# A change to a kernel

A Trainium2 kernel in raw Bass. Each change is traced through the code before it is run; then its result is given, and at the end why.

## The inputs

The reference program's inputs, by name, type and shape:

~~~text
x: float32 [1250, 512]
src: int32 [41250]
dst: int32 [41250]
edge_attr_512: float32 [41250, 512]
L0_gnn_virt_h: float32 [1, 512]
L0_gnn_virt_edge_index: int32 [2, 1]
L0_gnn_Wq: float32 [512, 512]
L0_gnn_Wk: float32 [512, 512]
L0_gnn_Wv: float32 [512, 512]
L0_gnn_bn_gamma: float32 [512]
L0_gnn_bn_beta: float32 [512]
L0_mix_w_qkv: float32 [512, 1536]
L0_mix_w_out: float32 [512, 512]
L0_mix_b_out: float32 [512]
L0_ffn_gate_w: float32 [8, 512]
L0_ffn_w1: float32 [8, 512, 128]
L0_ffn_b1: float32 [8, 128]
L0_ffn_w2: float32 [8, 128, 512]
L0_ffn_b2: float32 [8, 512]
L0_ffn_sw1: float32 [512, 512]
L0_ffn_sb1: float32 [512]
L0_ffn_sw2: float32 [512, 512]
L0_ffn_sb2: float32 [512]
L1_gnn_Wm: float32 [512, 512]
L1_gnn_bm: float32 [512]
L1_gnn_Wu: float32 [512, 1024]
L1_gnn_bu: float32 [512]
L1_gnn_gamma: float32 [512]
L1_gnn_beta: float32 [512]
L1_mix_qkv_w: float32 [1536, 512]
L1_mix_qkv_b: float32 [1536]
L1_mix_out_w: float32 [512, 512]
L1_mix_out_b: float32 [512]
L1_mix_ln_gamma: float32 [512]
L1_mix_ln_beta: float32 [512]
L1_ffn_attn_w: float32 [512, 1]
L1_ffn_attn_b: float32 [1]
L1_ffn_gate_w: float32 [512, 8]
L1_ffn_gate_b: float32 [8]
L1_ffn_w1: float32 [8, 512, 256]
L1_ffn_b1: float32 [8, 256]
L1_ffn_w2: float32 [8, 256, 512]
L1_ffn_b2: float32 [8, 512]
~~~

## The kernel

This version passes the check below. Parts that the changes do not touch are left out, as marked.

~~~python
import concourse.bass as bass
from concourse import mybir
from contextlib import ExitStack
import numpy as np
F32 = mybir.dt.float32
F32R = mybir.dt.float32r
BF16 = mybir.dt.bfloat16
FP16 = mybir.dt.float16
I32 = mybir.dt.int32
U32 = mybir.dt.uint32
U16 = mybir.dt.uint16
ALU = mybir.AluOpType
ACT = mybir.ActivationFunctionType
AX = mybir.AxisListType
ds = bass.ds
N = 1250
D = 512
E = 41250
H = 8
DH = D // H
P = 125
NT = N // P
NP = NT // 2
KT = D // 128
EC = 128
GC = 6
# ... lines 27 to 33 stand in the diff
        self.nc, self.ctx = nc, ctx
        self.banks = ctx.enter_context(nc.psum_tensor("banks", [128, 8, 512], F32))
        self.sems = []
    def sem(self, name):
        self.sems.append(self.nc.alloc_semaphore(name=name))
        return self.sems[-1]
    def clear(self):
        self.nc.clear_and_free_semaphores(self.sems)
        self.nc.all_engine_barrier()
# ... lines 43 to 284 stand in the diff
        for dram, hi, lo in pieces:
            rows = min(max(1, STAGE // hi.shape[-1]), hi.shape[1])
            self.pieces += [((dram, r, rows), hi[:, r:r + rows], lo[:, r:r + rows])
                            for r in range(0, hi.shape[1], rows)] if len(hi.shape) == 3 else [((dram, 0, 0), hi, lo)]
        self.stage = sb(f"{name}_stage", [128, stages, STAGE], F32)
        self.s_in = [k.sem(f"s_{name}_w_in{b}") for b in range(stages)]
        self.s_hi = k.sem(f"s_{name}_w_hi")
        self.s_lo = k.sem(f"s_{name}_w_lo")
    def view(self, n):
        hi = self.pieces[n][1]
        rows, size = hi.shape[0], hi.free_size()
        flat = self.stage[:rows, n % self.stages, 0:size]
        return flat if len(hi.shape) == 2 else flat.rearrange("p (a b) -> p a b", b=hi.shape[-1])
    def load(self, sp, *chosen, first=0, last=None):
        for n, ((dram, r, rows), _, _) in list(enumerate(self.pieces))[first:last]:
            if n >= self.stages:
                sp.wait_ge(self.s_lo, n - self.stages + 1)
# ... lines 302 to 306 left out
    def high(self, act):
        for n, (_, hi, _) in enumerate(self.pieces):
            act.wait_ge(self.s_in[n % self.stages], 16 * (n // self.stages + 1))
            act.copy(hi, self.view(n)).then_inc(self.s_hi, 1)
    def low(self, dve):
        for n, (_, hi, lo) in enumerate(self.pieces):
            dve.wait_ge(self.s_hi, n + 1)
            dve.tensor_tensor(lo, self.view(n), hi.bitcast(F32), ALU.subtract).then_inc(self.s_lo, 1)
    def split(self, pool):
        for n, (_, hi, lo) in enumerate(self.pieces):
            pool.wait_ge(self.s_in[n % self.stages], 16 * (n // self.stages + 1))
            pool.tensor_copy(hi, self.view(n)).then_inc(self.s_hi, 1)
            pool.wait_ge(self.s_hi, n + 1)
            pool.tensor_tensor(lo, self.view(n), hi.bitcast(F32), ALU.subtract).then_inc(self.s_lo, 1)
    def wait(self, pe, pieces=None):
        pe.wait_ge(self.s_lo, pieces or len(self.pieces))
def product(pe, out, lhs, rhs, at, terms, first=True, last=True):
    n = 0
    for term in terms:
        for a, b in ((0, 0), (0, 1), (1, 0)):
            l, r = at(lhs[a], rhs[b], term)
            n += 1
            ins = pe.matmul(out, l, r, start=first and n == 1, stop=last and n == 3 * len(terms))
    return ins
class Normed:
    def __init__(self, k, sb, name, x, mean, rstd, ident, bank, affine=None):
        self.k, self.x, self.mean, self.rstd, self.ident, self.bank = k, x, mean, rstd, ident, bank
        self.affine = affine
        self.xn = sb(f"{name}_xn", [P, 2, D], F32)
        self.hi = sb(f"{name}_hi", [128, KT, 2, P], F32R)
        self.lo = sb(f"{name}_lo", [128, KT, 2, P], F32R)
# ... lines 338 to 340 left out
        self.s_hi = k.sem(f"s_{name}_hi")
        self.s_lo = k.sem(f"s_{name}_lo")
# ... lines 343 to 368 left out
    def high(self, act, i, used=None, value=0, step=0, halves=(0, 1)):
        for h in halves:
            act.wait_ge(self.s_xt, 2 * i + h + 1)
            if used is not None:
                act.wait_ge(used, value + step * h)
            act.copy(self.hi[:, :, h, :], self.psum(h)).then_inc(self.s_hi, 1)
    def low(self, dve, i):
        for h in range(2):
            dve.wait_ge(self.s_xt, 2 * i + h + 1)
            dve.wait_ge(self.s_hi, 2 * i + h + 1)
            dve.tensor_tensor(self.lo[:, :, h, :], self.psum(h), self.hi[:, :, h, :].bitcast(F32),
                              ALU.subtract).then_inc(self.s_lo, 1)
    def wait(self, pe, i):
        pe.wait_ge(self.s_lo, 2 * i + 2)
# ... lines 383 to 386 left out
def chain(eng, sem, start=0):
    n = [start]
    def link(ins):
        n[0] += 1
        ins.then_inc(sem, 1)
        eng.wait_ge(sem, n[0])
    return link
class Stats:
    def __init__(self, k, sb, name, x, mean, rstd, again=None):
        self.x, self.mean, self.rstd, self.again = x, mean, rstd, again
        self.stats = sb(f"{name}_stats", [P, NT, k.nc.vector.BN_STATS_DIM], F32)
        self.mv = sb(f"{name}_mv", [P, NT, 2], F32)
        self.var = sb(f"{name}_var", [P, 2, NT], F32)
        self.s_bn = k.sem(f"s_{name}_bn")
# ... lines 401 to 403 left out
    def tile(self, dve, t, landed=None):
        if landed is not None:
            dve.wait_ge(landed, t * 16 + 16)
        dve.bn_stats(flat(self.stats, t), flat(self.x, t)).then_inc(self.s_bn, 1)
# ... lines 408 to 410 left out
    def finish(self, dve):
        mean, rstd, again, mv, var = self.mean, self.rstd, self.again, self.mv, self.var
        dve.wait_ge(self.s_bn, NT)
        for t in range(NT):
            dve.bn_aggr(mv[:, t, :], self.stats[:, t, :]).then_inc(self.s_ag, 1)
        dve.wait_ge(self.s_ag, NT)
        link = chain(dve, self.s_st)
# ... lines 418 to 428 left out
    def root(self, act):
        act.wait_ge(self.s_st, 2)
        act.activation(self.var[:, 1, :], self.var[:, 0, :], ACT.Sqrt).then_inc(self.s_sq, 1)
        if self.again is not None:
            act.wait_ge(self.s_st, 6)
            act.activation(self.var[:, 1, :], self.var[:, 0, :], ACT.Sqrt).then_inc(self.s_sq, 1)
def attention_phase(k, x, y, mean, rstd, counts, counts_d, ident, Wq, Wk, Wv):
    nc = k.nc
    banks = k.banks
    with ExitStack() as ctx:
        def sb(name, shape, dt):
            return ctx.enter_context(nc.sbuf_tensor(name, shape, dt))
# ... lines 441 to 443 left out
        with ExitStack() as inner:
# ... lines 445 to 464 left out
            def _(sp):
                w.load(sp)
                late.load(sp)
                sp.dma_start(counts_d.rearrange("t p a d -> p t a d"), counts[:, :, :, :]).then_inc(s_stc, 16)
                sp.wait_ge(s_stc, 16)
            @block.gpsimd
            def _(pool):
                pool.memset(vs[:, :, :, DH:DH + 1], 1.0).then_inc(s_one, 1)
                late.split(pool)
            @block.tensor
            def _(pe):
                xt.transposes(pe, 0)
                w.wait(pe, len(w.pieces) // 2)
                with pe.Fori(0, NP) as i:
                    xt.wait(pe, i)
                    xt.transposes(pe, i + 1)
                    for a in range(4):
                        pe.wait_ge(s_kl, 4 * i + a + 1)
                        product(pe, banks[:, 2 + a % 2, 0:2 * P], wk, xt.parts(), feature_tile(a),
                                range(KT)).then_inc(s_kp, 1)
                    w.wait(pe)
                    for h in range(2):
                        pe.wait_ge(s_vc, 2 * i + h + 1)
                        ins = product(pe, banks[:P, 4 + h, :], xt.parts(), wv, half_of(h), range(KT))
                        ins.then_inc(s_vp, 1)
# ... lines 490 to 548 left out
        block = ctx.enter_context(nc.Block())
# ... lines 550 to 644 left out
        def _(dve):
# ... lines 646 to 655 left out
            def divide(i, q):
                dve.wait_ge(s_ot, H * i + HG * (q + 1))
                out = banks[:P, 0:2, 0:HG * (DH + 1)].rearrange("p g (h d) -> p g h d", d=DH + 1)
                first = 6 * (2 * i + q)
# ... lines 660 to 681 left out
            with dve.Fori(0, NP) as i:
                clip(i, 0)
                for n in range(NU):
# ... lines 685 to 689 left out
                    cnt = counts[:, ds(2 * i, 2), 2 * u:2 * u + 2, :].rearrange("p g j d -> p j g d")
# ... lines 691 to 708 left out
def mix_phase(k, name, x, y, mean, rstd, ident, mask_in, head_cols, head_rows, wqkv, qkv_b, q_cols, wout, out_b, affine=None, base=None,
              norm=None):
    nc, banks = k.nc, k.banks
    with ExitStack() as ctx:
        def sb(nm, shape, dt):
            return ctx.enter_context(nc.sbuf_tensor(f"{name}_{nm}", shape, dt))
        def sem(nm):
            return k.sem(f"s_{name}_{nm}")
# ... lines 717 to 726 left out
        with ExitStack() as inner:
# ... lines 728 to 739 left out
            stats = Stats(k, sbi, f"{name}s", x, base[0], base[1], again=rstd) if base else None
# ... lines 741 to 757 left out
            s_one, s_f, s_w, s_wh = sem("one"), sem("f"), sem("w"), sem("wh")
# ... lines 759 to 792 left out
            def _(pool):
                pool.memset(ones[:, :], 1.0).then_inc(s_one, 1)
                late.split(pool)
                if norm:
                    pool.sem_inc(s_ba, 1)
                    pool.memset(sums_sq[:, :], 0.0).then_inc(s_ba, 1)
                    with pool.Fori(0, NP) as i:
                        for h in range(2):
                            pool.wait_ge(s_ba, 2 * i + h + 2)
                            pool.wait_ge(s_bs, 2 * i + h + 1)
                            pool.tensor_tensor(sums_sq[:, :], sums_sq[:, :], sq[:, h, :], ALU.add).then_inc(s_ba, 1)
            @block.tensor
            def _(pe):
# ... lines 806 to 828 left out
                def sums(i):
                    for h in range(2):
                        pe.wait_ge(s_kl, 2 * i + h + 1)
                        pe.wait_ge(s_vl, 2 * i + h + 3)
                        for j in range(KT):
                            c = slice(128 * j, 128 * (j + 1))
                            for a, b in ((vh, kh), (vh, kl), (vl, kh)):
                                pe.matmul(banks[:, 6, c], a[:, h, c], b[:, h, c], start=False, stop=False,
                                          skip_group_check=True)
# ... lines 838 to 856 left out
            def _(act):
# ... lines 858 to 861 left out
                with act.Fori(0, NP) as i:
                    for h in range(2):
                        if bias:
                            act.wait_ge(s_kb, 2 * i + h + 1)
                            src = kb[:, h, :]
                        else:
                            act.wait_ge(s_kp, 2 * i + h + 1)
                            src = banks[:P, 2 + h, :]
# ... lines 870 to 973 left out
        block = ctx.enter_context(nc.Block())
        def tile(a, t):
            return a[:, ds(t, 1), :].rearrange("p a f -> p (a f)")
# ... lines 977 to 1117 left out
def flat(a, t):
    return a[:, ds(t, 1), :].rearrange("p a f -> p (a f)")
def plain(a, b, c):
    return a[:, c, :], b[:, c, :]
def experts_phase(k, x, mean, rstd, ident, sel, gate_w, w1, sw1, w2, sw2, b1_cols, b2_rows):
    nc, banks = k.nc, k.banks
    EX, FT = 8, 12
    with ExitStack() as ctx:
        def sb(nm, shape, dt):
            return ctx.enter_context(nc.sbuf_tensor(f"moe_{nm}", shape, dt))
        def sem(nm):
            return k.sem(f"s_moe_{nm}")
        v1 = [sb(f"v1{a}", [128, KT, 1024], F32R) for a in range(2)]
# ... lines 1131 to 1145 left out
        stats = Stats(k, sb, "st1", x, mean, rstd)
# ... lines 1147 to 1159 left out
        s_ct = sem("ct")
# ... lines 1161 to 1168 left out
        block = ctx.enter_context(nc.Block())
# ... lines 1170 to 1172 left out
        def _(sp):
            sp.dma_start(b1[:, :], b1_cols).then_inc(s_bl, 16)
            sp.dma_start(hp[0:EX, :, :].rearrange("p a b -> p (a b)"), sel[:, 0:4 * P]).then_inc(s_bl, 16)
            sp.dma_start(hr[0:EX, :, :].rearrange("p a b -> p (a b)"), sel[:, 4 * P:8 * P]).then_inc(s_bl, 16)
            sp.dma_start(g1[0:EX, 0:2, :, :].rearrange("p a b c -> p (a b c)")[:, 0:EX * 128 - 8 * P],
                         sel[:, 8 * P:EX * 128]).then_inc(s_bl, 16)
            w.load(sp)
            late.load(sp)
        @block.gpsimd
        def _(pool):
            pool.iota(iota8[:, :], [[1, EX]], base=0, channel_multiplier=0,
                      allow_small_or_imprecise_dtypes=True).then_inc(s_c0, 1)
            late.split(pool)
# ... lines 1186 to 1273 left out
                def link(ins):
                    n[0] += 1
                    ins.then_inc(s_gs, 1)
                    dve.wait_ge(s_gs, LINKS * i + n[0])
# ... lines 1278 to 1327 left out
def graph_phase(k, x, y, mean, rstd, ident, deg, counts_d, esum_d, wm, wu, bias_rows, gamma, beta):
    nc, banks = k.nc, k.banks
    with ExitStack() as ctx:
        def sb(nm, shape, dt):
            return ctx.enter_context(nc.sbuf_tensor(f"gn_{nm}", shape, dt))
        def sem(nm):
            return k.sem(f"s_gn_{nm}")
# ... lines 1335 to 1348 left out
        at = [sb(f"at{a}", [128, KT, 2, P], F32R) for a in range(2)]
# ... lines 1350 to 1353 left out
        stats = sb("stats", [P, NT, nc.vector.BN_STATS_DIM], F32)
# ... lines 1355 to 1364 left out
        s_at = sem("at")
# ... lines 1366 to 1373 left out
        block = ctx.enter_context(nc.Block())
# ... lines 1375 to 1400 left out
        def _(pool):
            late.split(pool)
            pool.wait_ge(s_row, 32)
            with pool.Fori(0, NT) as t:
                pool.tensor_tensor(flat(y, t), flat(y, t), row[:, 1, :], ALU.add).then_inc(s_yb, 1)
        @block.tensor
        def _(pe):
# ... lines 1408 to 1424 left out
            with pe.Fori(0, NP) as i:
# ... lines 1426 to 1448 left out
                for h in range(2):
                    out = banks[:P, 4 + h, :]
                    product(pe, out, xt.parts(), wus, half_of(h), range(KT), last=False)
                    product(pe, out, mt, wus, lambda a, b, c: (a[:, c, h, :], b[:, KT + c, :]), range(KT), first=False,
                            last=False)
# ... lines 1454 to 1491 left out
        def _(dve):
# ... lines 1493 to 1565 left out
            for t in range(NT):
                dve.bn_aggr(mv[:, t, :], stats[:, t, :]).then_inc(s_bs, 1)
# ... lines 1568 to 1584 left out
def pooled_phase(k, x, mean, rstd, ident, attn_w, attn_b, gate_w, gate_b, w1, b1_cols, w2, b2, out):
    nc, banks = k.nc, k.banks
    EX, HT, TOP = 8, 2, 2
    with ExitStack() as ctx:
        def sb(nm, shape, dt):
            return ctx.enter_context(nc.sbuf_tensor(f"po_{nm}", shape, dt))
        def sem(nm):
            return k.sem(f"s_po_{nm}")
# ... lines 1593 to 1595 left out
        with ExitStack() as inner:
# ... lines 1597 to 1615 left out
            stats = Stats(k, sbi, "st3", x, mean, rstd)
            s_in, s_c, s_x, s_m, s_w, s_s = sem("in"), sem("c"), sem("x"), sem("m"), sem("w"), sem("s")
            s_pa, s_se = sem("pa"), sem("se")
            s_all, s_e, s_pl, s_gl, s_ge, s_gb = sem("all"), sem("e"), sem("pl"), sem("gl"), sem("ge"), sem("gb")
            block = inner.enter_context(nc.Block())
            @block.sync
            def _(sp):
                sp.dma_start(aw[:, :], attn_w.partition_broadcast(P)).then_inc(s_in, 16)
                sp.dma_start(ab[:, :], attn_b.partition_broadcast(P)).then_inc(s_in, 16)
                sp.dma_start(gw[:, :, :], gate_w.rearrange("(c p) e -> p c e", p=128)).then_inc(s_in, 16)
                sp.dma_start(gb[:, :], gate_b.partition_broadcast(1)).then_inc(s_in, 16)
            @block.gpsimd
            def _(pool):
                pool.memset(ones[:, :], 1.0)
                pool.iota(iota8[:, :], [[1, EX]], base=0, channel_multiplier=0,
                          allow_small_or_imprecise_dtypes=True).then_inc(s_c, 1)
                pool.wait_ge(s_in, 64)
                for t in range(NT):
                    pool.wait_ge(s_x, t + 1)
                    if t >= 2:
                        pool.wait_ge(s_w, t - 1)
                    pool.tensor_tensor(xw[:, t % 2, :], xa[:, t, :], aw[:, :], ALU.mult).then_inc(s_m, 1)
                pool.wait_ge(s_s, 4)
                pool.partition_all_reduce(glob[:, :], top[:, 0:1], 128, bass.bass_isa.ReduceOp.max).then_inc(s_all, 1)
            @block.vector
            def _(dve):
# ... lines 1642 to 1644 left out
                for t in range(NT + 2):
                    if t < NT:
                        dve.tensor_scalar(xa[:, t, :], x[:, t, :], mean[:, t:t + 1], rstd[:, t:t + 1], ALU.subtract,
                                          ALU.mult).then_inc(s_x, 1)
                    if t >= 2:
                        dve.wait_ge(s_m, t - 1)
                        dve.tensor_reduce(sc[:, 0, t - 2:t - 1], xw[:, t % 2, :], AX.X, ALU.add).then_inc(s_w, 1)
# ... lines 1652 to 1658 left out
                dve.wait_ge(s_all, 1)
                link(dve.tensor_scalar(top[:, 1:2], glob[:, :], -1.0, None, ALU.mult))
                dve.wait_ge(s_e, 1)
                dve.tensor_reduce(esum[:, :], sc[:, 1, :], AX.X, ALU.add).then_inc(s_se, 1)
# ... lines 1663 to 1679 left out
                for j, seen in ((0, r1[:, 3]), (1, r1[:, 4])):
                    best, least = r0[:, 3 + j:4 + j], r0[:, 5:6]
# ... lines 1682 to 1697 left out
            def _(act):
                stats.root(act)
                act.wait_ge(s_s, 5)
                act.activation(sc[:, 1, :], sc[:, 0, :], ACT.Exp, bias=top[:P, 1:2]).then_inc(s_e, 1)
                act.wait_ge(s_s, 10)
                act.activation(r1[:, 2], r1[:, 1], ACT.Exp).then_inc(s_ge, 1)
            @block.tensor
            def _(pe):
                pe.wait_ge(s_c, 1)
                pe.wait_ge(s_e, 1)
                pe.wait_ge(s_pa, NT)
                for c in range(KT):
                    pe.matmul(banks[:, 0, c:c + 1], acc[:, c * 128:(c + 1) * 128], ones[:, 0:1], start=True, stop=True)
                pe.wait_ge(s_se, 1)
                pe.matmul(banks[:, 1, 0:1], ones[:, :], esum[:, :], start=True, stop=True).then_inc(s_pl, 1)
                pe.wait_ge(s_s, 7)
                for c in range(KT):
                    ins = pe.matmul(banks[0:1, 2, 0:EX], pl[:, c:c + 1], gw[:, c, :], start=c == 0, stop=c == KT - 1)
                ins.then_inc(s_gl, 1)
                pe.wait_ge(s_gb, 1)
                pe.matmul(banks[:P, 3, 0:TOP], ones[0:1, 0:P], gn[:, :], start=True, stop=True).then_inc(s_gb, 1)
        FT = TOP * HT
        v1 = [sb(f"v1{a}", [128, KT, FT * 128], F32R) for a in range(2)]
# ... lines 1721 to 1739 left out
        s_b1, s_one = sem("b1"), sem("one")
# ... lines 1741 to 1747 left out
        block = ctx.enter_context(nc.Block())
        @block.sync
        def _(sp):
            e = [sp.value_load(chosen[0:1, j:j + 1], min_val=0, max_val=EX - 1) for j in range(TOP)]
            for j in range(TOP):
                sp.dma_start(b1[:, j * HT:(j + 1) * HT], b1_cols[ds(e[j], 1)].rearrange("a p f -> (a p) f"))\
                  .then_inc(s_b1, 16)
            w.load(sp, e)
            with sp.Fori(0, NT) as t:
                sp.wait_ge(s_y, TOP * t + TOP + 2)
                sp.dma_start(out[ds(t * P, P), :], flat(x, t)).then_inc(s_out, 16)
            sp.wait_ge(s_out, NT * 16)
# ... lines 1760 to 1782 left out
        def _(act):
# ... lines 1784 to 1787 left out
            with act.Fori(0, NP) as i:
                for f in range(FT):
# ... lines 1790 to 1794 left out
                    act.copy(ht[0][:, f, :, :].rearrange("p h n -> p (h n)"), hf[:, f % 2, :]).then_inc(s_hh, 1)
# ... lines 1796 to 1801 left out
        def _(dve):
# ... lines 1803 to 1808 left out
            with dve.Fori(0, NP) as i:
                xt.rows(dve, i + 1)
                for f in range(FT):
                    dve.wait_ge(s_hh, FT * i + f + 1)
                    dve.tensor_tensor(ht[1][:, f, :, :].rearrange("p h n -> p (h n)"), hf[:, f % 2, :],
                                      ht[0][:, f, :, :].bitcast(F32).rearrange("p h n -> p (h n)"),
                                      ALU.subtract).then_inc(s_hl, 1)
                xt.low(dve, i + 1)
                for n in range(2 * TOP):
# ... lines 1818 to 1822 left out
                    dve.scalar_tensor_tensor(flat(x, t), eo[:, n % 2, :], gcol[:, j:j + 1], flat(x, t), ALU.mult,
                                             ALU.add).then_inc(s_y, 1)
def graph_transformer(nc, x_in, src, dst, edge_attr, ident_in, mask_in, head_cols, head_rows, sel_in, mean_in,
                      wq, wk, wv, bn_gamma, bn_beta, mix0_wqkv, mix0_wout, mix0_bout,
                      f0_gate, f0_w1, f0_sw1, f0_w2, f0_sw2, f0_b1, f0_b2,
                      gn_wm, gn_wu, gn_bias, gn_gamma, gn_beta,
                      mix1_wqkv, mix1_b, mix1_bq, mix1_wout, mix1_bout, mix1_gamma, mix1_beta,
                      f1_attn_w, f1_attn_b, f1_gate_w, f1_gate_b, f1_w1, f1_b1, f1_w2, f1_b2, out):
    counts_d = nc.dram_tensor("edge_counts", [NT, P, NT, P], U16).ap()
    esum_d = nc.dram_tensor("edge_sums", [NT, P, D], F32).ap()
    with ExitStack() as ctx:
        k = Kernel(nc, ctx)
        ident = k.keep("ident", [128, 128], F32)
        mean = k.keep("mean", [P, NT], F32)
# ... lines 1837 to 1843 stand in the diff
            with ExitStack() as inner:
                def sb(name, shape, dt):
# ... lines 1846 to 1857 stand in the diff
                      norm=(mean_in, bn_gamma, bn_beta))
            x, y = y, x
            experts_phase(k, x, mean, rstd, ident, sel_in, f0_gate, f0_w1, f0_sw1, f0_w2, f0_sw2, f0_b1, f0_b2)
            k.clear()
            mix_phase(k, "mix1", x, y, mean, again, ident, mask_in, head_cols, head_rows, mix1_wqkv, mix1_b, mix1_bq, mix1_wout, mix1_bout,
                      affine=(mix1_gamma, mix1_beta), base=(mean, rstd))
            graph_phase(k, x, y, mean, rstd, ident, deg, counts_d, esum_d, gn_wm, gn_wu, gn_bias, gn_gamma, gn_beta)
            pooled_phase(k, y, mean, rstd, ident, f1_attn_w, f1_attn_b, f1_gate_w, f1_gate_b, f1_w1, f1_b1, f1_w2, f1_b2, out)
def lay_out(i):
    def swap(name, *axes):
        return i[name].transpose(*axes) if axes else i[name].T
    def edges(name, pad):
        a = np.pad(i[name], (0, G * GE - E), constant_values=pad)
        return a.reshape(G * GC, EC).T
    bm, bu = i["L1_gnn_bm"], i["L1_gnn_bu"]
    zero = np.zeros_like(bm)
    return {
        "x": i["x"],
        "src": edges("src", 4095),
        "dst": edges("dst", N),
        "edge_attr": np.pad(i["edge_attr_512"], ((0, G * GE - E), (0, 0))),
# ... lines 1879 to 1883 left out
        "mean_of_nodes": np.full((128, 128), 1.0 / N, np.float32),
# ... lines 1885 to 1915 left out
~~~

## The check

Each version is built for the chip and then run in the instruction-level simulator with its race detector on. The run must end, and the outputs must be finite and agree with the reference within bounds. A version can fail by a data race, a semaphore race, a deadlock, NaN or inf, wrong values, a read of memory that it has not written, or a refusal by the build. The simulator fills memory that was never written with NaN and refuses most reads of bytes that still belong to an earlier tile.

## Change 1, to the kernel above

~~~diff
--- before.py
+++ after.py
@@ -27,7 +27,9 @@
 GE = GC * EC
 G = -(-E // GE)
 STAGE = 2 * D
-POOL_LO = (0, 1, 3, 4)
+CH = G * GC
+UP = 3
+WIN = 64
 EPS = 1e-5
 class Kernel:
     def __init__(self, nc, ctx):
@@ -43,242 +45,231 @@
         self.sems = []
     def keep(self, name, shape, dt):
         return self.ctx.enter_context(self.nc.sbuf_tensor(name, shape, dt))
-def edge_phase(k, src, dst, edge_attr, counts, esum_d, deg, ident, x_in, x, stats):
+def edge_phase(k, src, dst, edge_attr, counts, esum_d, deg, ident, ident_in, x_in, x, stats):
     nc = k.nc
     ctx = ExitStack()
     with ctx:
         def sb(name, shape, dt):
             return ctx.enter_context(nc.sbuf_tensor(name, shape, dt))
         SW = 418
-        idx_i = sb("idx_i", [128, 2, G * GC], I32)
-        dst_f = sb("dst_f", [128, G * GC], F32)
-        src_f = sb("src_f", [128, G * GC], F32)
-        gext = sb("gext", [128, 2, G], F32)
-        gall = sb("gall", [128, 2, G], F32)
-        tcol = sb("tcol", [1, 2, NT, G], F32)
-        gnum = sb("gnum", [1, 2, NT, G], F32)
-        tmask = sb("tmask", [1, 3, NT, G], F32)
-        tlim = sb("tlim", [1, 6, NT], F32)
-        tab = sb("tab", [1, 3, NT], I32)
+        NS = 2 * UP
+        CP = CH // 3
+        W2 = 2 * NT
+        SHIFT = 16 * CH
+        wins = ((0, WIN), (WIN, P))
+        idx_i = sb("idx_i", [128, 2, CH], I32)
+        dst_f = sb("dst_f", [128, 2 * CH], F32)
+        src_f = sb("src_f", [128, 2 * CH], F32)
+        cext = sb("cext", [CP, 2, 3], F32)
+        wlim = sb("wlim", [CP, 2, W2, 3], F32)
+        cnum = sb("cnum", [CP, 2, W2, 3], F32)
+        wmask = sb("wmask", [CP, 3, W2, 3], F32)
+        wext = sb("wext", [CP, 2 * W2], F32)
+        wcol = sb("wcol", [2 * W2, 1], F32)
+        span = sb("span", [1, 8, NT, 2], F32)
+        ni = sb("ni", [1, 2, NT], I32)
+        nf = sb("nf", [1, 6, NT], F32)
+        tab = sb("tab", [1, 4, NT], I32)
         iota_s = sb("iota_s", [128, 3 * SW], FP16)
-        iota_t = sb("iota_t", [128, NT, P + 1], FP16)
-        raw = sb("raw", [128, GC, D], F32)
-        e_hi = sb("e_hi", [128, GC, D], F32R)
-        e_lo = sb("e_lo", [128, GC, D], F32R)
-        oh_s = sb("oh_s", [128, GC, 3 * SW], BF16)
-        oh_d = sb("oh_d", [128, GC, P + 1], F32R)
+        raw = sb("raw", [128, NS, D], F32)
+        oh_s = sb("oh_s", [128, NS, 3 * SW], BF16)
+        oh_d = sb("oh_d", [128, NS, WIN], F32)
         oh_db = oh_d[:, :, :].bitcast(BF16).rearrange("p c (n two) -> p c n two", two=2)[:, :, :, 1]
-        zero_b = sb("zero_b", [128, D], BF16)
-        ct = sb("ct", [128, 3 * SW], F32)
-        es = sb("es", [P, D], F32)
-        s_idx = k.sem("s_idx")
+        ct = sb("ct", [P, 3 * SW], F32)
+        es = sb("es", [P, 2, D], F32)
+        s_const = k.sem("s_const")
+        s_dstin = k.sem("s_dstin")
+        s_srcin = k.sem("s_srcin")
         s_iota = k.sem("s_iota")
         s_big = k.sem("s_big")
+        s_dst = k.sem("s_dst")
+        s_rows = k.sem("s_rows")
         s_prep = k.sem("s_prep")
-        s_all = k.sem("s_all")
+        s_wt = k.sem("s_wt")
         s_tab = k.sem("s_tab")
-        s_raw = [k.sem(f"s_raw{c}") for c in range(GC)]
-        s_hi = [k.sem(f"s_hi{c}") for c in range(GC)]
-        s_lo = [k.sem(f"s_lo{c}") for c in range(GC)]
-        s_oh = [k.sem(f"s_oh{c}") for c in range(GC)]
-        s_use = [k.sem(f"s_use{c}") for c in range(GC)]
+        s_raw = [k.sem(f"s_raw{c}") for c in range(NS)]
+        s_oh = [k.sem(f"s_oh{c}") for c in range(NS)]
+        s_use = [k.sem(f"s_use{c}") for c in range(NS)]
         s_fin = k.sem("s_fin")
         s_ct = k.sem("s_ct")
         s_es = k.sem("s_es")
-        s_ste = k.sem("s_ste")
+        s_ste = [k.sem(f"s_ste{b}") for b in range(2)]
         s_x = k.sem("s_x")
-        s_xu = k.sem("s_xu")
         s_tr = k.sem("s_tr")
         s_tre = k.sem("s_tre")
         banks = k.banks
         block = ctx.enter_context(nc.Block())
         edge_h = edge_attr.rearrange("(c p) f -> c p f", p=EC)
         def visits(eng, t):
-            v0 = eng.value_load(tab[0:1, 0, ds(t, 1)], min_val=0, max_val=NT * G)
-            v1 = eng.value_load(tab[0:1, 1, ds(t, 1)], min_val=1, max_val=NT * G)
+            v0 = eng.value_load(tab[0:1, 0, t:t + 1], min_val=0, max_val=NT * CH)
+            v1 = eng.value_load(tab[0:1, 1, t:t + 1], min_val=1, max_val=NT * CH)
             return v0, v1
+        def first_chunks(eng, t):
+            return [eng.value_load(tab[0:1, 2 + w, t:t + 1], min_val=0, max_val=2 * SHIFT) for w in range(2)]
         @block.sync
         def _(sp):
-            sp.dma_start(idx_i[:, 0, :], src).then_inc(s_idx, 16)
-            sp.dma_start(idx_i[:, 1, :], dst).then_inc(s_idx, 16)
+            sp.dma_start(idx_i[:, 1, :], dst).then_inc(s_dstin, 16)
+            sp.dma_start(idx_i[:, 0, :], src).then_inc(s_srcin, 16)
             sp.wait_ge(s_tab, 1)
-            with sp.Fori(0, NT) as t:
+            for t in range(NT):
                 v0, v1 = visits(sp, t)
-                shift = sp.value_load(tab[0:1, 2, ds(t, 1)], min_val=0, max_val=2 * NT * G)
+                at = first_chunks(sp, t)
                 with sp.Fori(v0, v1) as v:
-                    g = sp.snap(nc.s_assert_within(v + shift - NT * G, 0, G - 1))
-                    for c in range(GC):
-                        sp.wait_ge(s_lo[c], v + 1)
-                        sp.dma_start(raw[:, c, :], edge_h[ds(GC * g + c, 1), :, :].rearrange("a p f -> (a p) f"))\
-                          .then_inc(s_raw[c], 16)
-            sp.wait_ge(s_ste, NT * 16 + 16)
-            sp.wait_ge(s_x, NT * 16 + 16)
+                    for j in range(UP):
+                        for w in range(2):
+                            c = 2 * j + w
+                            n = sp.snap(UP * v + at[w] + (j - SHIFT))
+                            g = sp.snap(nc.s_assert_within(n - (n > CH - 1) * (n - (CH - 1)), 0, CH - 1))
+                            sp.wait_ge(s_use[c], v + 1)
+                            sp.dma_start(raw[:, c, :], edge_h[ds(g, 1), :, :].rearrange("a p f -> (a p) f"))\
+                              .then_inc(s_raw[c], 16)
+            for b in range(2):
+                sp.wait_ge(s_ste[b], NP * 16)
         @block.gpsimd
         def _(pool):
-            pool.iota(tcol[:, 0, :, :], [[P, NT], [0, G]], base=0, channel_multiplier=0,
+            pool.iota(wlim[:, 0, :, :].rearrange("p (t w) c -> p t w c", w=2), [[P, NT], [WIN, 2], [0, 3]], base=0,
+                      channel_multiplier=0, allow_small_or_imprecise_dtypes=True)
+            pool.iota(wlim[:, 1, :, :].rearrange("p (t w) c -> p t w c", w=2), [[P, NT], [P - WIN, 2], [0, 3]],
+                      base=WIN, channel_multiplier=0, allow_small_or_imprecise_dtypes=True)
+            pool.iota(cnum[:, 0, :, :], [[0, W2], [-CP, 3]], base=CH, channel_multiplier=-1,
                       allow_small_or_imprecise_dtypes=True)
-            pool.iota(tcol[:, 1, :, :], [[P, NT], [0, G]], base=P, channel_multiplier=0,
-                      allow_small_or_imprecise_dtypes=True)
-            pool.iota(gnum[:, 0, :, :], [[0, NT], [1, G]], base=1, channel_multiplier=0,
-                      allow_small_or_imprecise_dtypes=True)
-            pool.iota(gnum[:, 1, :, :], [[0, NT], [-1, G]], base=G, channel_multiplier=0,
+            pool.iota(cnum[:, 1, :, :], [[0, W2], [CP, 3]], base=1, channel_multiplier=1,
                       allow_small_or_imprecise_dtypes=True).then_inc(s_iota, 1)
-            pool.wait_ge(s_prep, 5)
-            pool.partition_all_reduce(gall[:, :, :].rearrange("p a g -> p (a g)"),
-                                      gext[:, :, :].rearrange("p a g -> p (a g)"), 128,
-                                      bass.bass_isa.ReduceOp.max).then_inc(s_all, 1)
             pool.iota(iota_s[:, :], [[1, 3 * SW]], base=0, channel_multiplier=0,
-                      allow_small_or_imprecise_dtypes=True)
-            pool.iota(iota_t[:, :, :], [[P, NT], [1, P + 1]], base=0, channel_multiplier=0,
                       allow_small_or_imprecise_dtypes=True).then_inc(s_big, 1)
-            for c in POOL_LO:
-                pool.sem_inc(s_lo[c], 1)
-            pool.wait_ge(s_tab, 1)
-            with pool.Fori(0, NT) as t:
-                v0, v1 = visits(pool, t)
-                with pool.Fori(v0, v1) as v:
-                    for c in POOL_LO:
-                        pool.wait_ge(s_hi[c], v + 1)
-                        pool.wait_ge(s_use[c], v + 1)
-                        pool.tensor_tensor(e_lo[:, c, :], raw[:, c, :], e_hi[:, c, :].bitcast(F32),
-                                           ALU.subtract).then_inc(s_lo[c], 1)
-        @block.scalar
-        def _(act):
-            def rows_of(t):
-                act.dma_start(flat(x, t), x_in[ds(t * P, P), :]).then_inc(s_x, 16)
-            rows_of(0)
-            act.sem_inc(s_es, 1)
-            act.sem_inc(s_ste, 16)
-            act.sem_inc(s_ct, 1)
-            act.wait_ge(s_tab, 1)
-            with act.Fori(0, NT) as t:
-                v0, v1 = visits(act, t)
-                with act.Fori(v0, v1) as v:
-                    for c in range(GC):
-                        act.wait_ge(s_raw[c], v * 16 + 16)
-                        act.wait_ge(s_use[c], v + 1)
-                        act.copy(e_hi[:, c, :], raw[:, c, :]).then_inc(s_hi[c], 1)
-                act.wait_ge(s_fin, t + 1)
-                act.wait_ge(s_tr, t + 1)
-                act.copy(ct[:P, :].rearrange("p (b f) -> p b f", b=3), banks[:P, 0:3, 0:SW]).then_inc(s_ct, 1)
-                act.wait_ge(s_ste, t * 16 + 16)
-                act.copy(es[:, :], banks[:P, 3, :]).then_inc(s_es, 1)
-                act.wait_ge(s_ct, t + 2)
-                act.copy(deg[:, ds(t, 1)], ct[:P, N:N + 1])
-                act.wait_ge(s_xu, t + 1)
-                rows_of(act.snap(nc.s_assert_within((t + 1) % NT, 0, NT - 1)))
-                act.wait_ge(s_es, t + 2)
-                act.dma_start(esum_d[ds(t, 1), :, :].rearrange("t p f -> (t p) f"),
-                              es[:, :]).then_inc(s_ste, 16)
-            stats.root(act)
         @block.vector
         def _(dve):
-            dve.wait_ge(s_idx, 32)
-            dve.tensor_copy(src_f[:, :], idx_i[:, 0, :]).then_inc(s_prep, 1)
-            dve.tensor_copy(dst_f[:, :], idx_i[:, 1, :]).then_inc(s_prep, 1)
-            def counts_out(t):
-                dve.tensor_copy(counts[:, ds(t, 1), 0:8, :].rearrange("p t (b a) f -> p (t b) (a f)", b=2),
-                                banks[:P, 4:6, 0:4 * P])
-                dve.tensor_copy(counts[:, ds(t, 1), 8:NT, :].rearrange("p t a f -> p (t a f)"),
-                                banks[:P, 6, 0:2 * P]).then_inc(s_tre, 1)
-            dve.memset(banks[:, 4:7, :], 0.0)
-            dve.memset(oh_s[:, :, N:], 1.0)
-            dve.memset(zero_b[:, :], 0.0).then_inc(s_prep, 1)
-            dve.wait_ge(s_prep, 3)
-            dg = dst_f[:, :].rearrange("p (g c) -> p g c", c=GC)
-            dve.tensor_reduce(gext[:, 0, :], dg, AX.X, ALU.max).then_inc(s_prep, 1)
-            dve.tensor_reduce(gext[:, 1, :], dg, AX.X, ALU.min, negate=True).then_inc(s_prep, 1)
-            dve.wait_ge(s_all, 1)
+            dve.memset(dst_f[:, CH:], float(N)).then_inc(s_dst, 1)
+            dve.memset(src_f[:, CH:], 4095.0).then_inc(s_dst, 1)
+            dve.memset(oh_s[:, :, N:], 1.0).then_inc(s_dst, 1)
+            dve.wait_ge(s_dstin, 16)
+            dve.tensor_copy(dst_f[:, 0:CH], idx_i[:, 1, :]).then_inc(s_dst, 1)
+            dve.wait_ge(s_srcin, 16)
+            dve.tensor_copy(src_f[:, 0:CH], idx_i[:, 0, :]).then_inc(s_dst, 1)
+            link = chain(dve, s_prep)
+            dve.wait_ge(s_rows, 1)
+            dst_rows = banks[:CP, 7, 0:3 * EC].rearrange("p (c e) -> p c e", e=EC)
+            link(dve.tensor_reduce(cext[:, 0, :], dst_rows, AX.X, ALU.max))
+            link(dve.tensor_reduce(cext[:, 1, :], dst_rows, AX.X, ALU.min))
             dve.wait_ge(s_iota, 1)
-            step = [5]
-            def link(ins):
-                step[0] += 1
-                ins.then_inc(s_prep, 1)
-                dve.wait_ge(s_prep, step[0])
-            gmax = gall[0:1, 0:1, :].to_broadcast([1, NT, G])
-            gmin = gall[0:1, 1:2, :].to_broadcast([1, NT, G])
-            link(dve.tensor_tensor(tmask[:, 0], gmax, tcol[:, 0], ALU.is_ge))
-            link(dve.scalar_tensor_tensor(tmask[:, 1], gmin, -1.0, tcol[:, 1], ALU.mult, ALU.is_lt))
-            link(dve.tensor_tensor(tmask[:, 2], tmask[:, 0], tmask[:, 1], ALU.mult))
-            link(dve.tensor_tensor(tmask[:, 0], tmask[:, 2], gnum[:, 0], ALU.mult))
-            link(dve.tensor_tensor(tmask[:, 1], tmask[:, 2], gnum[:, 1], ALU.mult))
-            hi, lo, cnt, one, v1, v0 = (tlim[:, i, :] for i in range(6))
-            link(dve.tensor_reduce(hi, tmask[:, 0], AX.X, ALU.max))
-            link(dve.tensor_reduce(lo, tmask[:, 1], AX.X, ALU.max))
-            link(dve.tensor_scalar(lo, lo, -1.0, float(G), ALU.mult, ALU.add))
-            link(dve.tensor_scalar(lo, lo, float(G - 1), None, ALU.min))
-            link(dve.tensor_tensor(cnt, hi, lo, ALU.subtract))
-            link(dve.tensor_scalar(cnt, cnt, 1.0, None, ALU.max))
-            link(dve.memset(one, 1.0))
-            link(dve.tensor_tensor_scan(v1, one, cnt, 0.0, ALU.mult, ALU.add))
-            link(dve.tensor_tensor(v0, v1, cnt, ALU.subtract))
-            link(dve.tensor_tensor(lo, lo, v0, ALU.subtract))
-            link(dve.tensor_copy(tab[:, 0, :], v0))
-            link(dve.tensor_copy(tab[:, 1, :], v1))
-            link(dve.tensor_scalar(tab[:, 2, :], lo, float(NT * G), None, ALU.add))
-            for c in range(GC):
-                if c not in POOL_LO:
-                    dve.sem_inc(s_lo[c], 1)
+            most = cext[:, 0:1, :].to_broadcast([CP, W2, 3])
+            least = cext[:, 1:2, :].to_broadcast([CP, W2, 3])
+            link(dve.tensor_tensor(wmask[:, 0], most, wlim[:, 0], ALU.is_ge))
+            link(dve.tensor_tensor(wmask[:, 1], least, wlim[:, 1], ALU.is_lt))
+            link(dve.tensor_tensor(wmask[:, 2], wmask[:, 0], wmask[:, 1], ALU.mult))
+            link(dve.tensor_tensor(wmask[:, 0], wmask[:, 2], cnum[:, 0], ALU.mult))
+            link(dve.tensor_tensor(wmask[:, 1], wmask[:, 2], cnum[:, 1], ALU.mult))
+            link(dve.tensor_reduce(wext[:, :], wmask[:, 0:2, :, :].rearrange("p a w c -> p (a w) c"), AX.X, ALU.max))
+            dve.wait_ge(s_wt, 1)
+            link(dve.tensor_reduce(wcol[:, :], banks[0:2 * W2, 6, 0:CP], AX.X, ALU.max))
+            dve.wait_ge(s_wt, 2)
+            ends = banks[0:1, 6, 128:128 + 2 * W2].rearrange("p (a t w) -> p a t w", a=2, w=2)
+            link(dve.tensor_scalar(span[:, 0], ends[:, 0], -1.0, float(CH), ALU.mult, ALU.add))
+            link(dve.tensor_tensor(span[:, 1], ends[:, 1], span[:, 0], ALU.subtract))
+            link(dve.tensor_reduce(nf[:, 0, :], span[:, 1], AX.X, ALU.max))
+            link(dve.tensor_scalar(nf[:, 1, :], nf[:, 0, :], 3.0 * UP, float(UP - 1), ALU.max, ALU.add))
+            link(dve.tensor_scalar(ni[:, 0, :], nf[:, 1, :], 171.0, None, ALU.mult))
+            link(dve.tensor_scalar(ni[:, 1, :], ni[:, 0, :], 9, None, ALU.arith_shift_right))
+            link(dve.tensor_copy(nf[:, 2, :], ni[:, 1, :]))
+            link(dve.memset(nf[:, 3, :], 1.0))
+            link(dve.tensor_tensor_scan(nf[:, 4, :], nf[:, 3, :], nf[:, 2, :], 0.0, ALU.mult, ALU.add))
+            link(dve.tensor_tensor(nf[:, 5, :], nf[:, 4, :], nf[:, 2, :], ALU.subtract))
+            link(dve.tensor_copy(tab[:, 0, :], nf[:, 5, :]))
+            link(dve.tensor_copy(tab[:, 1, :], nf[:, 4, :]))
+            for w in range(2):
+                link(dve.scalar_tensor_tensor(span[:, 2 + w, :, 0], nf[:, 5, :], -float(UP), span[:, 0, :, w],
+                                              ALU.mult, ALU.add))
+                link(dve.tensor_scalar(tab[:, 2 + w, :], span[:, 2 + w, :, 0], float(SHIFT), None, ALU.add))
             dve.sem_inc(s_tab, 1)
             dve.wait_ge(s_big, 1)
-            with dve.Fori(0, NT) as t:
+            dve.wait_ge(s_dst, 5)
+            for t in range(NT):
                 v0, v1 = visits(dve, t)
-                shift = dve.value_load(tab[0:1, 2, ds(t, 1)], min_val=0, max_val=2 * NT * G)
+                at = first_chunks(dve, t)
                 with dve.Fori(v0, v1) as v:
-                    g = dve.snap(nc.s_assert_within(v + shift - NT * G, 0, G - 1))
-                    for c in range(GC):
-                        chunk = ds(g * GC + c, 1)
-                        dve.wait_ge(s_use[c], v + 1)
-                        dve.tensor_scalar(oh_s[:, c, 0:N], iota_s[:, 0:N], src_f[:, chunk], None, ALU.is_equal)
-                        tile_nodes = iota_t[:, ds(t, 1), :].rearrange("p a f -> p (a f)")
-                        dve.tensor_scalar(oh_d[:, c, :], tile_nodes, dst_f[:, chunk], None,
-                                          ALU.is_equal).then_inc(s_oh[c], 1)
-                        if c not in POOL_LO:
-                            dve.wait_ge(s_hi[c], v + 1)
-                            dve.tensor_tensor(e_lo[:, c, :], raw[:, c, :], e_hi[:, c, :].bitcast(F32),
-                                              ALU.subtract).then_inc(s_lo[c], 1)
+                    for j in range(UP):
+                        for w, (lo, hi) in enumerate(wins):
+                            c = 2 * j + w
+                            g = dve.snap(nc.s_assert_within(UP * v + at[w] + (j - SHIFT), 0, 2 * CH - 1))
+                            dve.wait_ge(s_use[c], v + 1)
+                            dve.tensor_scalar(oh_d[:, c, 0:hi - lo], iota_s[:, t * P + lo:t * P + hi],
+                                              dst_f[:, ds(g, 1)], None, ALU.is_equal)
+                            dve.tensor_scalar(oh_s[:, c, 0:N], iota_s[:, 0:N], src_f[:, ds(g, 1)], None,
+                                              ALU.is_equal).then_inc(s_oh[c], 1)
                 stats.tile(dve, t, s_x)
-                dve.wait_ge(stats.s_bn, t + 1)
-                dve.sem_inc(s_xu, 1)
-                dve.wait_ge(s_tr, t + 1)
-                counts_out(dve.snap(nc.s_assert_within((t + NT - 1) % NT, 0, NT - 1)))
-            dve.wait_ge(s_tr, NT + 1)
-            dve.wait_ge(s_tre, NT)
-            counts_out(NT - 1)
             stats.finish(dve)
         @block.tensor
         def _(pe):
-            for c in range(GC):
+            pe.wait_ge(s_const, 16)
+            pe.wait_ge(s_dst, 4)
+            for c in range(3):
+                ins = pe.transpose(banks[:CP, 7, c * EC:(c + 1) * EC], dst_f[:, c * CP:(c + 1) * CP], ident[:, :])
+            ins.then_inc(s_rows, 1)
+            pe.wait_ge(s_prep, 8)
+            pe.transpose(banks[0:2 * W2, 6, 0:CP], wext[:, :], ident[:CP, :CP]).then_inc(s_wt, 1)
+            pe.wait_ge(s_prep, 9)
+            pe.transpose(banks[0:1, 6, 128:128 + 2 * W2], wcol[:, :], ident[:2 * W2, :2 * W2]).then_inc(s_wt, 1)
+            for c in range(NS):
                 pe.sem_inc(s_use[c], 1)
-            pe.sem_inc(s_tr, 1)
             pe.wait_ge(s_tab, 1)
-            with pe.Fori(0, NT) as t:
+            def visit(v, s, first, last):
+                for j in range(UP):
+                    start, stop = first and j == 0, last and j == UP - 1
+                    for w in range(2):
+                        pe.wait_ge(s_oh[2 * j + w], v + 1)
+                    for b in range(3):
+                        for w, (lo, hi) in enumerate(wins):
+                            pe.matmul(banks[lo:hi, 4 * s + b, 0:SW], oh_db[:, 2 * j + w, 0:hi - lo],
+                                      oh_s[:, 2 * j + w, b * SW:(b + 1) * SW], start=start, stop=stop, skip_group_check=True)
+                    for w in range(2):
+                        pe.wait_ge(s_raw[2 * j + w], v * 16 + 16)
+                    for w, (lo, hi) in enumerate(wins):
+                        ins = pe.matmul(banks[lo:hi, 4 * s + 3, :], oh_d[:, 2 * j + w, 0:hi - lo], raw[:, 2 * j + w, :],
+                                        start=start, stop=stop, skip_group_check=True)
+                        ins.then_inc(s_use[2 * j + w], 1)
+                return ins
+            def counts_back(t):
+                pe.wait_ge(s_ct, t + 1)
+                for a in range(NT):
+                    ins = pe.transpose(banks[:P, 4 * (t % 2) + a // 4, a % 4 * P:(a % 4 + 1) * P],
+                                       ct[:, a * P:(a + 1) * P], ident[:P, :P])
+                ins.then_inc(s_tr, 1)
+            for t in range(NT):
                 v0, v1 = visits(pe, t)
-                pe.wait_ge(s_ct, t + 1)
-                pe.wait_ge(s_es, t + 1)
-                for b in range(3):
-                    pe.matmul(banks[:P, b, 0:SW], zero_b[:, 0:P], zero_b[:, 0:SW], start=True, stop=False)
-                pe.matmul(banks[:P, 3, :], zero_b[:, 0:P], zero_b[:, :], start=True, stop=False)
-                with pe.Fori(v0, v1) as v:
-                    for c in range(GC):
-                        pe.wait_ge(s_oh[c], v + 1)
-                        for b in range(3):
-                            pe.matmul(banks[:P, b, 0:SW], oh_db[:, c, 0:P], oh_s[:, c, b * SW:(b + 1) * SW],
-                                      start=False, stop=False)
-                        pe.wait_ge(s_hi[c], v + 1)
-                        pe.matmul(banks[:P, 3, :], oh_d[:, c, 0:P], e_hi[:, c, :], start=False, stop=False)
-                        pe.wait_ge(s_lo[c], v + 2)
-                        pe.matmul(banks[:P, 3, :], oh_d[:, c, 0:P], e_lo[:, c, :], start=False,
-                                  stop=False).then_inc(s_use[c], 1)
-                for b in range(3):
-                    pe.matmul(banks[:P, b, 0:SW], zero_b[:, 0:P], zero_b[:, 0:SW], start=False, stop=True)
-                pe.matmul(banks[:P, 3, :], zero_b[:, 0:P], zero_b[:, :], start=False, stop=True).then_inc(s_fin, 1)
-                pe.wait_ge(s_ct, t + 2)
-                pe.wait_ge(s_tre, t + 1)
-                for a in range(NT):
-                    last = pe.transpose(banks[:P, 4 + a // 4, a % 4 * P:(a % 4 + 1) * P], ct[:P, a * P:(a + 1) * P],
-                                        ident[:P, :P])
-                last.then_inc(s_tr, 1)
+                if t >= 2:
+                    pe.wait_ge(s_tre, t - 1)
+                    pe.wait_ge(s_es, t - 1)
+                visit(v0, t % 2, True, False)
+                if t:
+                    counts_back(t - 1)
+                with pe.Fori(v0 + 1, v1 - 1) as v:
+                    visit(v, t % 2, False, False)
+                visit(v1 - 1, t % 2, False, True)
+                pe.sem_inc(s_fin, 1)
+            counts_back(NT - 1)
+        @block.scalar
+        def _(act):
+            act.dma_start(ident[:, :], ident_in).then_inc(s_const, 16)
+            act.dma_start(x[:, 0, :], x_in[0:P, :]).then_inc(s_x, 16)
+            for t in range(NT):
+                s = t % 2
+                act.wait_ge(s_fin, t + 1)
+                if t >= 2:
+                    act.wait_ge(s_ste[s], t // 2 * 16)
+                act.copy(es[:, s, :], banks[:P, 4 * s + 3, :]).then_inc(s_es, 1)
+                act.copy(ct[:, :].rearrange("p (b f) -> p b f", b=3), banks[:P, 4 * s:4 * s + 3, 0:SW]).then_inc(s_ct, 1)
+                if t + 1 < NT:
+                    act.dma_start(x[:, t + 1, :], x_in[(t + 1) * P:(t + 2) * P, :]).then_inc(s_x, 16)
+                act.wait_ge(s_es, t + 1)
+                act.dma_start(esum_d[t], es[:, s, :]).then_inc(s_ste[s], 16)
+                act.wait_ge(s_ct, t + 1)
+                act.copy(deg[:, t:t + 1], ct[:, N:N + 1])
+                act.wait_ge(s_tr, t + 1)
+                act.copy(counts[:, t, 0:8, :].rearrange("p (b a) f -> p b (a f)", b=2),
+                         banks[:P, 4 * s:4 * s + 2, 0:4 * P])
+                act.copy(counts[:, t, 8:NT, :].rearrange("p a f -> p (a f)"),
+                         banks[:P, 4 * s + 2, 0:2 * P]).then_inc(s_tre, 1)
+            stats.root(act)
 class Weights:
     def __init__(self, k, sb, name, pieces, stages=2):
         self.pieces, self.stages = [], stages
@@ -1837,7 +1828,6 @@
         rstd = k.keep("rstd", [P, NT], F32)
         again = k.keep("again", [P, NT], F32)
         deg = k.keep("deg", [P, NT], F32)
-        s_const = k.sem("s_const")
         with ExitStack() as rows:
             x = rows.enter_context(nc.sbuf_tensor("rows_x", [P, NT, D], F32))
             y = rows.enter_context(nc.sbuf_tensor("rows_y", [P, NT, D], F32))
@@ -1846,12 +1836,7 @@
                     return inner.enter_context(nc.sbuf_tensor(name, shape, dt))
                 counts = sb("counts", [P, NT, NT, P], U16)
                 stats = Stats(k, sb, "st0", x, mean, rstd)
-                with nc.Block() as block:
-                    @block.sync
-                    def _(sp):
-                        sp.dma_start(ident[:, :], ident_in).then_inc(s_const, 16)
-                        sp.wait_ge(s_const, 16)
-                edge_phase(k, src, dst, edge_attr, counts, esum_d, deg, ident, x_in, x, stats)
+                edge_phase(k, src, dst, edge_attr, counts, esum_d, deg, ident, ident_in, x_in, x, stats)
                 attention_phase(k, x, y, mean, rstd, counts, counts_d, ident, wq, wk, wv)
             k.clear()
             mix_phase(k, "mix0", x, y, mean, rstd, ident, mask_in, head_cols, head_rows, mix0_wqkv, None, None, mix0_wout, mix0_bout,
~~~

### Trace

1. Hunks in order.
- Constants: `POOL_LO` goes; `CH = G * GC`, `UP = 3` and `WIN = 64` come.
- `edge_phase` buffers: e_hi, e_lo, the grouped tables and iota_t go. Slots become six `raw`/`oh_s`/`oh_d`, with wlim, cnum, wmask, wext, wcol, span, ni, nf, `tab` of 4 rows and a double `es`.
- Semaphores: s_const, s_dstin, s_srcin, s_dst, s_rows, s_wt and a pair `s_ste[b]` come; s_hi, s_lo, s_all and s_xu go.
- Sync: per-window chunk loads. Pool: only iotas. Vector: limits, one-hots, stats. Tensor: transposes, `visit`, `counts_back` over banks 0-3 and 4-7. Scalar: ident and x loads, evacuation, `deg`, `counts`.
- Caller: the ident block goes and `ident_in` is passed.

2. Sizes. G = ceil(41250/768) = 54, CH = 324, CP = 108, W2 = 20, NS = 6, SHIFT = 5184. The transposes of `dst_f[:, c * CP:(c + 1) * CP]` give [108,128] in bank 7. `wext` [108,40] gives [40,108] in bank 6, and `wcol` [40,1] gives [1,40] at columns 128:168. All outputs are fp32 and fit one bank.

3. Are the waits in the table chain counted right? Links: two reduces (1, 2), three masks (3-5), two products... the mask group is is_ge, is_lt and mult (3, 4, 5), then two mults (6, 7), then `wext` (8). `pe.wait_ge(s_prep, 8)` matches, and `wcol` is 9, matching the next wait. `s_dst` 4 is the dst copy after three memsets, all on the in-order Vector queue. Ident is guarded by `pe.wait_ge(s_const, 16)`. These close.

4. Do the visit counts hold? nf1 = max(count, 9) + 2, at least 11; 11*171 = 1881, and >>9 gives 3. For 326, 55746>>9 = 108, which is floor(326/3). So there are at least three visits, and `Fori(v0 + 1, v1 - 1)` has at least one trip. Window limits are 125t+64w from below, and 64+125t+61w from above, so windows end at 64 and 125. First chunk = 324 - max(324 - n). An empty window starts at 324, where `dst_f` is filled with 1250 and matches nothing, since `iota_s` tile columns reach 1249. The DMA index n > 323 is clamped to 323. Fp16 is exact at these values. No fault.

5. Slots. For v = 0, `s_use[c]` starts at 1 by `pe.sem_inc(s_use[c], 1)`, so the load and one-hot for visit 0 go. Visit v's last matmul on slot c increments it to v+2, releasing visit v+1. `s_raw[c]` therefore has one DMA in flight, and `v * 16 + 16` is exact. `oh_s` is written after `oh_d` on Vector and carries `s_oh[c]`; bank matmuls of both windows wait for both. The bf16 view takes the high half of 1.0, which is bf16 1.0. Slots close.

6. PSUM flags. Windows write partitions 0-63 and 64-124, quadrants 0-1 and 2-3. Per the Trainium skill's PSUM page the first-matmul flag clears only the quadrants written, so the two starts in one bank do not disturb each other. Start occurs at j = 0 of the first visit only.

7. Who tells Scalar that the accumulation ended? Before, `s_fin` was attached: `pe.matmul(banks[:P, 3, :], ... stop=True).then_inc(s_fin, 1)`. Now it is `visit(v1 - 1, t % 2, False, True)` followed by a bare `pe.sem_inc(s_fin, 1)`. The returned `ins` is dropped; it carries only `s_use`. For t = 0: the last issued instructions are fp32 matmuls on bank 3, partitions 0:64 with `s_use[4]`, then 64:125 with `s_use[5]`. Tensor waits on neither before the increment. Scalar does `act.wait_ge(s_fin, 1)` and at once `act.copy(es[:, 0, :], banks[:P, 3, :])`. The PSUM page states that an increment on a sequencer instruction waits only for dispatch of earlier engine instructions, and must be attached to the producing matmul or a drain. So is another order present? Scalar waits on no `s_use`, `s_oh` or `s_raw`. None is present: the 512-column fp32 matmul on bank 3 and the Scalar read of the same bank and quadrants are unordered. Other bare increments in printed code are either initial values or, as in the removed `dve.wait_ge(stats.s_bn, t + 1)` before `dve.sem_inc(s_xu, 1)`, follow a completion wait; `dve.sem_inc(s_tab, 1)` follows the last link's wait. This one has none. How the builder lowers `sem_inc` is not printed; a draining form would remove this finding.

8. The removed `s_xu`. Scalar issues x tile 0 on `s_x` at the start, then x tile 1 after `s_fin` 1 and two copies. Does anything order tile 0's landing before tile 1's issue? The Vector wait `landed` (s_x >= 16) comes after its visits and gates nothing that `s_fin` 1 needs. So both DMAs can be in flight on one semaphore, and the wait for 16 can be met by a mixture of their increments, the case the DMA page warns of. Tiles 1 and 2 repeat it at 32. This is a possible semaphore race, independent of step 7. In time tile 0 has a whole tile of visits to land, so only a detector based on ordering would object.

9. Remaining evacuation. `es` slot reuse: t = 2 waits `s_ste[0]` >= 16, t = 3 waits `s_ste[1]` >= 16, the end waits 80 each for five stores. Closes. `counts_back(t - 1)` waits `s_ct` >= t, attached to the ct copy, so its writes into banks 0-2 follow the reads. `ct` is rewritten after `s_tr` >= t+1. At t = 2 Tensor waits `s_tre` >= 1 and `s_es` >= 1, enough for set 0. At t = 1 set 1 holds banks 6 and 7, whose table reads ended before `s_tab`. No cyclic wait: Scalar at t needs `s_tr` t+1, given after Tensor's first visit of t+1, which waits only for t-1 evacuations.

10. Build risks. Static unrolling of ten tiles makes many value loads and snaps; register release is not printed. Operands are legal: fp32 by fp32, column starts at 0 and 64, no Pool access to PSUM.

11. Weighing. The table, slots and double buffering hold. Two orders are lost: the completion order of the last matmuls before Scalar's PSUM read, met first at t = 0 on every run, and the sharing of `s_x` by overlapping DMAs, noticed at the following x load. The first is the forecast, a data race on PSUM bank 3; the semaphore race is second.

Verdict before the run: it fails with a data race (chance of passing: 21 in 100).

### Result

The version failed with a data race.

~~~text
PsumBankConflict: PSUM bank conflict (core 0): Activation READ(banks) and the earlier PE WRITE(banks) both use PSUM bank 3, partitions 0-31, and nothing orders them: the earlier instruction is PE instruction #148 and engine Activation is only synchronized with PE instructions through #125.
Prior Instruction I-3818 :  PE Matmult wait:S[s_raw5]>=R[PE_tmp_3790] out=[dt.float32@banks_set+1536:[[4096, 64], [1, 512]]] in=[dt.float32@raw_set+2048:[[3072, 128], [1, 512]], dt.float32@oh_d_set+256:[[384, 128], [1, 64]]] start_tensor_calc=False stop_tensor_calc=True tile_size=(128, 64) tile_position=(0, 0)  update:S[s_use4]++1
Current Instruction I-5338 : ACT TensorCopy wait:S[s_fin]>=1 out=[dt.float32@es_set:[[1024, 125], [1, 512]]] in=[dt.float32@banks_set+1536:[[4096, 125], [1, 512]]]  update:S[s_es]++1
~~~

## Trying a fix

Step 7 found it: `s_fin` releases Activation's bank 3 read while PE matmul #148, carrying `s_use4`, is unordered past #125. Tensor must see the last visit's `s_use[4]` and `s_use[5]` at `v1 + 1` first. Step 8's overlapping `s_x` loads also lack a completion wait.

~~~diff
--- before.py
+++ after.py
@@ -246,4 +246,6 @@
                     visit(v, t % 2, False, False)
                 visit(v1 - 1, t % 2, False, True)
+                for c in range(NS - 2, NS):
+                    pe.wait_ge(s_use[c], v1 + 1)
                 pe.sem_inc(s_fin, 1)
             counts_back(NT - 1)
@@ -260,4 +262,5 @@
                 act.copy(ct[:, :].rearrange("p (b f) -> p b f", b=3), banks[:P, 4 * s:4 * s + 3, 0:SW]).then_inc(s_ct, 1)
                 if t + 1 < NT:
+                    act.wait_ge(s_x, t * 16 + 16)
                     act.dma_start(x[:, t + 1, :], x_in[(t + 1) * P:(t + 2) * P, :]).then_inc(s_x, 16)
                 act.wait_ge(s_es, t + 1)
~~~

Visit `v1 - 1` raises each slot to `v1 + 1`, so `s_fin` now follows both bank 3 writes and, in queue order, the writes to the other banks. Tensor waits only on its own issued matmuls, and Scalar on a load it already issued, so neither wait closes a cycle. Later tiles, not yet reached by the run, remain the risk. Chance of passing: 82 in 100.

The patched version failed with a data race.

~~~text
RaceCondition: Single-core race (core 0)
WRITE(ct) without proper synchronization with prior op READ(ct) which is Activation instruction #7, but this WRITE is only synchronized with Activation instructions through #4.
Prior Instruction I-5385 : ACT TensorCopy wait:S[s_ct]>=1 out=[dt.float32@deg_set:[[10, 125], [1, 1]]] in=[dt.float32@ct_set+1250:[[1254, 125], [1, 1]]] 
Current Instruction I-5391 : ACT TensorCopy out=[dt.float32@ct_set:[[1254, 125], [1, 1254]]] in=[dt.float32@banks_set+2048:[[4096, 125], [512, 3], [1, 418]]]  update:S[s_ct]++1
~~~

### A second try, on top of the first

The first fault is gone: Activation now passes its bank 3 read. A hidden one shows. In tile 0 Activation issues two loads, the `es` copy (#3) and the `ct` copy (#4), then two DMAs, then `deg` (#7), which reads `ct[:, N:N + 1]`. It attaches no increment. In tile 1 the next `ct` copy overwrites that column, but Activation has only waited for `s_ct` at 1, so it knows instructions through #4. `s_tr` proves the transposes' reads of `ct`, not this one. The change removed the path by which `s_hi` brought Activation's progress back through Tensor. A completion after `deg` is needed: the second `counts` copy follows it in the queue and raises `s_tre`, so a wait for `s_tre` at `t` suffices. No other printed Activation copy in this loop overwrites a buffer still unwaited.

~~~diff
--- before.py
+++ after.py
@@ -260,4 +260,6 @@
                     act.wait_ge(s_ste[s], t // 2 * 16)
                 act.copy(es[:, s, :], banks[:P, 4 * s + 3, :]).then_inc(s_es, 1)
+                if t:
+                    act.wait_ge(s_tre, t)
                 act.copy(ct[:, :].rearrange("p (b f) -> p b f", b=3), banks[:P, 4 * s:4 * s + 3, 0:SW]).then_inc(s_ct, 1)
                 if t + 1 < NT:
~~~

At tile t, `s_tre` reaches t through Activation's own `counts` copy of tile t - 1, queued after `deg`, so the wait proves the read of `ct` finished and cannot close a cycle. It takes no space and adds no increment, so Tensor's `s_tre` counts stand. The remaining risk is a later fault, in tiles from 1 on or in the phases that read `counts` and `deg`; none was found in the printed lines. Chance of passing: 83 in 100.

The patched version passed the check.

The run confirms the patched version, built and simulated, not run on a chip. It cures both faults. The wait on `s_use[4]` is more than needed, since matmuls complete in program order and `s_use[5]` covers it. Tensor gives up queueing past a tile's last matmuls before they finish, and overlapping `x` loads are given up too. The `s_x` hunk was not tested alone, so no run shows its need.

## Why change 1 failed

The deciding rule is on the Trainium skill's PSUM page: an increment on a sequencer instruction signals dispatch of earlier work, not its completion. The passing kernel was protected by an increment attached to its last bank 3 matmul, `stop=True).then_inc(s_fin, 1)`.

The second fault turns on a like rule: the check does not count Scalar's queue order as completion, so a buffer that a Scalar copy still reads may be overwritten by a later Scalar copy only after a wait or an explicit drain that covers the read. Before, Tensor's waits on `s_hi` preceded `s_fin` and carried that order.

From the first fault a chip can be harmed too, when the two overlap in time: by the same page, a Scalar read colliding with a Tensor write in one bank and quadrant raises an error and mostly returns wrong data. No chip run is shown. Whether a chip would meet the second fault is not shown either; what is shown is that the check asks for its wait.

The trace in hindsight. Step 7 decided the first fault. It left open how `sem_inc` is lowered; the first message settles that it does not order the last matmuls for Scalar.

Step 9 missed the second fault: it rests the rewrite of `ct` on `s_tr`, which covers the transposes' reads but not `deg`'s. Step 11's count of two lost orders is therefore short by this one.

Recounted: 11*171 = 1881 and >>9 gives 3; 326 gives 108; `s_prep` reaches 8 at `wext` and 9 at `wcol`; five stores make 80.

Step 8's overlapping loads on one `s_x` are closed in the patched version by a wait before each next load. Without it, tile 1's increments are ordered after neither Vector's wait for 16 nor tile 0's increments. That the failing version would also be refused for it is likely, not run. Step 10's doubt about register release is settled by the build reaching the simulator.

To carry over. Check that a semaphore announcing a PSUM result rides on the last matmul itself, on a later matmul or on a drain, or is raised after a drain or after a wait for that matmul's completion; a bare `sem_inc` that follows neither such a wait nor a drain is not enough. When a handshake is removed, check whether a later DMA's increments are now ordered after neither an earlier wait on the same semaphore nor the increments that this wait counts, and whether an engine's own reads of a reused buffer are still covered by a wait.
